# A change to a kernel

A Trainium2 kernel in raw Bass. Each change is traced through the code before it is run; then its result is given, and at the end why.

## The inputs

From the reference program:

~~~python
kernel_name = 'mk_seq_preln_d1_jaxref_r4_8678d0'
_drawn_inputs = setup_inputs
def setup_inputs(seed: int=0):
    np.random.seed(seed)
    _w = jnp.asarray
    def _L0_attn_setup():
        import math
        import jax, jax.numpy as jnp
        import numpy as np
        N_HEADS = 8
        EPS = 1e-05
        key = jax.random.key(seed)
        ks = jax.random.split(key, 5)
        B, L, D = (4, 512, 256)
        w_scale = 0.02
        return {'x': jax.random.normal(ks[0], (B, L, D), dtype=jnp.float32), 'Wq': jax.random.normal(ks[1], (D, D), dtype=jnp.float32) * w_scale, 'Wk': jax.random.normal(ks[2], (D, D), dtype=jnp.float32) * w_scale, 'Wv': jax.random.normal(ks[3], (D, D), dtype=jnp.float32) * w_scale, 'Wo': jax.random.normal(ks[4], (D, D), dtype=jnp.float32) * w_scale, 'gn_weight': jnp.ones((D,), dtype=jnp.float32), 'gn_bias': jnp.zeros((D,), dtype=jnp.float32)}
    _L0_attn_in = _L0_attn_setup()
    def _L0_ffn_setup():
        import jax, jax.numpy as jnp
        import numpy as np
        MAX_VAL = 100.0
        key = jax.random.key(seed)
        k1, k2, k3 = jax.random.split(key, 3)
        B, S, D_IN, D_OUT = (4, 2048, 256, 256)
        x = jax.random.normal(k1, (B, S, D_IN), dtype=jnp.float32)
        weights = jax.random.normal(k2, (D_OUT, D_IN), dtype=jnp.float32)
        scale = jnp.ones((D_OUT,), dtype=jnp.float32)
        bias = jax.random.normal(k3, (D_OUT,), dtype=jnp.float32)
        return {'x': x, 'weights': weights, 'scale': scale, 'bias': bias}
    _L0_ffn_in = _L0_ffn_setup()
    _d = {'L0_attn_x': _L0_attn_in['x'], 'L0_attn_Wq': _L0_attn_in['Wq'], 'L0_attn_Wk': _L0_attn_in['Wk'], 'L0_attn_Wv': _L0_attn_in['Wv'], 'L0_attn_Wo': _L0_attn_in['Wo'], 'L0_attn_gn_weight': _L0_attn_in['gn_weight'], 'L0_attn_gn_bias': _L0_attn_in['gn_bias'], 'L0_ffn_weights': _L0_ffn_in['weights'], 'L0_ffn_scale': _L0_ffn_in['scale'], 'L0_ffn_bias': _L0_ffn_in['bias']}
    _x0 = _d['L0_attn_x']
    _d['L0_attn_x'] = jax.random.normal(jax.random.fold_in(jax.random.key(seed), 1), (8, 512, 256), dtype=_x0.dtype)
    del _x0
    return _d
def setup_inputs(seed=0):
    import zlib
    import numpy as np
    out = dict(_drawn_inputs(seed))
    spreads = {'L0_attn_gn_weight': (1.0, 0.2),
     'L0_attn_gn_bias': (0.0, 0.298),
     'L0_ffn_scale': (1.0, 0.2)}
    factors = {}
    for name, (base, spread) in spreads.items():
        noise = np.random.default_rng([zlib.crc32(name.encode()), seed]).standard_normal(out[name].shape)
        drawn = base * np.exp(spread * noise) if base else spread * noise
        out[name] = jnp.asarray(drawn.astype(out[name].dtype))
    for name, factor in factors.items():
        out[name] = (out[name] * factor).astype(out[name].dtype)
    return out
~~~

## The kernel

This version passes the check below. Parts that the changes do not touch are left out, as marked.

~~~python
from contextlib import ExitStack
import numpy as np
import concourse.bass as bass
from concourse import mybir
F32 = mybir.dt.float32
F16 = mybir.dt.float16
ALU = mybir.AluOpType
ACT = mybir.ActivationFunctionType
P = 128
B = 8
L = 512
D = 256
H = 8
DH = D // H
KC = D // P
HG = P // DH
NT = L // P
EPS = 1e-5
MAX_VAL = 100.0
class Seq:
    def __init__(self, offset, turn=None):
        self.offset, self.turn = offset, turn
        self.parity = offset % 2
    def __add__(self, k):
        return Seq(self.offset + k, self.turn)
    def count(self, each, more=0):
        fixed = self.offset * each + more
        return fixed if self.turn is None else self.turn * (2 * each) + fixed
    def same_parity_count(self, each, more=0):
        fixed = self.offset // 2 * each + more
        return fixed if self.turn is None else self.turn * each + fixed
    def is_(self, n):
        return self.turn is None and self.offset == n
def build(nc, x, wq_n, wk_n, wv_n, wo_t, ffn_t, columns, decay_q, decay_k, squares, out):
    x_v = x.rearrange("b (j p) c -> b p j c", p=P)
    out_v = out.rearrange("b (j p) c -> b p j c", p=P)
    halves = lambda w: w.rearrange("(k p) n -> p k n", p=P)
    with ExitStack() as ctx:
        def sb(name, shape, dt=F32):
            return ctx.enter_context(nc.sbuf_tensor(name, shape, dt))
        def sem(name):
            return ctx.enter_context(nc.semaphore(name))
# ... lines 43 to 61 left out
        wsign = sb("wsign", [P, KC, D], F16)
        cols = sb("cols", [P, 4, KC])
# ... lines 64 to 66 left out
        ident, causal, same_head, head_avg = (sq[:, n, :] for n in range(4))
        neg_half = sb("neg_half", [P, NT])
# ... lines 69 to 86 left out
        gm = sb("gm", [P, KC])
# ... lines 88 to 92 left out
        gz = sb("gz", [P, KC])
        gve = sb("gve", [P, KC])
        grs = sb("grs", [P, KC])
        gscale = sb("gscale", [P, KC])
        gms = sb("gms", [P, KC])
        gbias = sb("gbias", [P, KC])
        yn = sb("yn", [P, KC, L])
        yh = sb("yh", [P, KC, L], F16)
        yl = sb("yl", [P, KC, L], F16)
        x1 = [sb(f"x1_{p}", [P, NT, D]) for p in range(2)]
        st2 = sb("st2", [P, NT, 6])
        mv2 = sb("mv2", [P, NT, 2])
        nm2 = sb("nm2", [P, NT])
        ve2 = sb("ve2", [P, NT])
        rs2 = sb("rs2", [P, NT])
        nb2 = sb("nb2", [P, NT])
        xn2 = sb("xn2", [P, NT, D])
        hi = sb("hi", [P, KC, L], F16)
        lo = sb("lo", [P, KC, L], F16)
        fT = sb("fT", [P, KC, L])
        clipped = sb("clipped", [P, KC, L])
        res = [sb(f"res{p}", [P, NT, D]) for p in range(2)]
        ps = ctx.enter_context(nc.psum_tensor("ps", [P, 8, 512], F32))
        Y, STATE, MISC = 4, 6, 7
        w_in, squares_in, tables_in = sem("w_in"), sem("squares_in"), sem("tables_in")
        x_in = [sem(f"x_in{p}") for p in range(2)]
        stored = [sem(f"stored{p}") for p in range(2)]
# ... lines 120 to 125 left out
        xnT_ps, q_ps, k_ps, v_ps = sem("xnT_ps"), sem("q_ps"), sem("k_ps"), sem("v_ps")
        gn_ps, wo_ps, ktok_ps = sem("gn_ps"), sem("wo_ps"), sem("ktok_ps")
        scores_ps = sem("scores_ps")
        state_ps = sem("state_ps")
        y_ps = sem("y_ps")
        xn2T_ps, ffn_ps, back_ps = sem("xn2T_ps"), sem("ffn_ps"), sem("back_ps")
        aggr1, ln1_st = sem("aggr1"), sem("ln1_st")
        q_sb, k_sb = sem("q_sb"), sem("k_sb")
        gn_st = sem("gn_st")
        x1_sb = sem("x1_sb")
        aggr2, ln2_st = sem("aggr2"), sem("ln2_st")
        masked = sem("masked")
        state_sb = sem("state_sb")
        xl_sb, yh_sb, yl_sb = sem("xl_sb"), sem("yh_sb"), sem("yl_sb")
        lo_sb, clip_sb = sem("lo_sb"), sem("clip_sb")
        xh_sb, v_sb, yn_sb, ktok_sb = sem("xh_sb"), sem("v_sb"), sem("yn_sb"), sem("ktok_sb")
        hi_sb, fT_sb = sem("hi_sb"), sem("fT_sb")
        const_ok, x_copied = sem("const_ok"), sem("x_copied")
        rs1_ok, xn_ok, grs_ok, rs2_ok, nb2_ok, xn2_ok, res_ok = (
            sem(n) for n in ("rs1_ok", "xn_ok", "grs_ok", "rs2_ok", "nb2_ok", "xn2_ok", "res_ok"))
        xn2b_ok = sem("xn2b_ok")
        UNITS = NT * KC
        GN_STEPS = 16
        UNIT = 1024.0
        FITS = 2.0 ** 14
        FREE = 1
        N_W = 3 * 16
        def steps(eng, step):
            step(Seq(0), True)
            with eng.Fori(0, (B - 2) // 2) as r:
                odd = Seq(1, r)
                step(odd, True)
                step(odd + 1, True)
            step(Seq(B - 1), True, last=True)
            step(Seq(B), False, last=True)
        block = ctx.enter_context(nc.Block())
        def xn_bank(s, kc):
            return MISC if s.is_(0) and kc == 1 else STATE
        @block.sync
        def _(sp):
            def load_x(s):
                if not s.is_(1):
                    sp.wait_ge(xn_ok, (s + -1).count(1))
                    sp.wait_ge(x_copied, (s + -1).count(1))
                sp.dma_start(xs[s.parity][:, :, :], x_v[s.count(1)]).then_inc(x_in[s.parity], 16)
            sp.dma_start(xs[0][:, :, :], x_v[0]).then_inc(x_in[0], 16)
            rows = lambda w: w.rearrange("(g p) n -> p g n", p=P)
            sp.dma_start(wn[0][:, :, :], rows(wq_n)).then_inc(weight_in[0], 16)
            sp.dma_start(wn[1][:, :, :], rows(wk_n)).then_inc(weight_in[1], 16)
            sp.dma_start(sq[:, :, :], squares.rearrange("n p m -> p n m")).then_inc(squares_in, 16)
            sp.dma_start(wn[2][:, :, :], rows(wv_n)).then_inc(weight_in[2], 16)
            sp.dma_start(dq[:, :, :], halves(decay_q)).then_inc(tables_in, 16)
            sp.dma_start(dk[:, :, :], halves(decay_k)).then_inc(tables_in, 16)
            for sbuf, dram in ((cols, columns), (wo, halves(wo_t)), (wf, halves(ffn_t))):
                sp.dma_start(sbuf[:, :, :], dram).then_inc(w_in, 16)
            sp.dma_start(xs[1][:, :, :], x_v[1]).then_inc(x_in[1], 16)
            def step(cur, has_cur, last=False):
                if cur.is_(0):
                    return
                if not last:
                    load_x(cur + 1)
            steps(sp, step)
            for p in range(2):
                sp.wait_ge(stored[p], 16 * (B // 2) + FREE)
        @block.tensor
        def _(pe):
            def xn_transposes(s, kc):
                if kc == 0:
                    pe.wait_ge(xn_ok, s.count(1, 1))
                elif not s.is_(0):
                    pe.wait_ge(xl_sb, s.count(2, 1))
                for j in range(NT):
                    mm = pe.transpose(ps[:, xn_bank(s, kc), j * P:(j + 1) * P], xn[:, j, kc * P:(kc + 1) * P], ident)
                mm.then_inc(xnT_ps, 1)
            PARTS = ((0, 0), (0, 1), (1, 0))
            def project_qk(s, m, bank, done, g, kcs=range(KC)):
                for kc in kcs:
                    if m == 0 and g == 0:
                        pe.wait_ge(xl_sb, s.count(2, kc + 1))
                    for n, (pw, px) in enumerate(PARTS):
                        mm = pe.matmul(ps[:, bank + g, :], w16T[m][:, pw, kc, g * P:(g + 1) * P],
                                       (xh, xl)[px][:, kc, :], start=(kc == 0 and n == 0),
                                       stop=(kc == KC - 1 and n == len(PARTS) - 1))
                if kc == KC - 1:
                    mm.then_inc(done, 1)
            def project_v(s, half):
                bank = (MISC, STATE)[half]
                for j in range(2):
                    t, n = 2 * half + j, 0
                    for px, pw in PARTS:
                        for kc in range(KC):
                            mm = pe.matmul(ps[:, bank, j * D:(j + 1) * D], (xh, xl)[px][:, kc, t * P:(t + 1) * P],
                                           w16T[2][:, pw, kc, :], start=(n == 0), stop=(n == 3 * KC - 1))
                            n += 1
                mm.then_inc(v_ps, 1)
            def out_projection(s, half):
                for j in range(2):
                    t, n = 2 * half + j, 0
                    for py, pw in PARTS:
                        for kc in range(KC):
                            mm = pe.matmul(ps[:, Y + half, j * D:(j + 1) * D], (yh, yl)[py][:, kc, t * P:(t + 1) * P],
                                           wo16[:, pw, kc, :], start=(n == 0), stop=(n == 3 * KC - 1))
                            n += 1
                mm.then_inc(wo_ps, 1)
            def k_transposes(s, half):
                for j in range(2):
                    c = 2 * half + j
                    for g in range(KC):
                        mm = pe.transpose(ps[:, 2 + half, j * D + g * P:j * D + (g + 1) * P],
                                          kT[:, g, c * P:(c + 1) * P], ident)
                mm.then_inc(ktok_ps, 1)
            def scores(s, u):
                c, g = divmod(u, KC)
                for h in range(HG):
                    if u and h % 2 == 0:
                        pe.wait_ge(masked, s.count(2 * UNITS, 2 * u - 1 + h // 2))
                    rows = slice(h * DH, (h + 1) * DH)
                    mm = pe.matmul(ps[:, h, 0:P], kT[rows, g, c * P:(c + 1) * P], qT[rows, g, c * P:(c + 1) * P],
                                   start=True, stop=True)
                    if h % 2:
                        mm.then_inc(scores_ps, 1)
            def update_state(s, c):
                if c == 0:
                    pe.wait_ge(v_sb, s.count(2, 2))
                    pe.wait_ge(ktok_sb, s.count(2, 1))
                else:
                    pe.wait_ge(state_sb, s.count(3, c))
                for g in range(KC):
                    mm = pe.matmul(ps[:, STATE, g * P:(g + 1) * P], ktok[:, c, g * P:(g + 1) * P],
                                   v[:, c, g * P:(g + 1) * P], start=(c == 0 and g == 0), stop=(c == NT - 2),
                                   skip_group_check=True)
                mm.then_inc(state_ps, 1)
# ... lines 258 to 271 left out
            def xn2_transposes(s, kc):
                if kc == 0:
                    pe.wait_ge(xn2_ok, s.count(1, 1 + FREE))
                    pe.wait_ge(xn2b_ok, s.count(1, 1))
                for j in range(NT):
                    mm = pe.transpose(ps[:, MISC, j * P:(j + 1) * P], xn2[:, j, kc * P:(kc + 1) * P], ident)
                mm.then_inc(xn2T_ps, 1)
            def ffn(s, o):
                n = 0
                for part in (hi, lo):
                    for kc in range(KC):
                        mm = pe.matmul(ps[:, MISC, :], wsign[:, kc, o * P:(o + 1) * P], part[:, kc, :],
                                       start=(n == 0), stop=(n == 2 * KC - 1))
                        n += 1
                mm.then_inc(ffn_ps, 1)
            def back_transposes(s, half):
                for j in range(2):
                    t = 2 * half + j
                    for o in range(KC):
                        mm = pe.transpose(ps[:, MISC, j * D + o * P:j * D + (o + 1) * P],
                                          clipped[:, o, t * P:(t + 1) * P], ident)
                mm.then_inc(back_ps, 1)
            def second_half(s, n):
                if n == 0:
                    xn2_transposes(s, 0)
                elif n == 1:
                    pe.wait_ge(lo_sb, s.count(2, 1))
                    xn2_transposes(s, 1)
                elif n == 2:
                    pe.wait_ge(lo_sb, s.count(2, 2))
                    ffn(s, 0)
                elif n == 3:
                    pe.wait_ge(fT_sb, s.count(2, 1))
                    ffn(s, 1)
                elif n == 4:
                    pe.wait_ge(clip_sb, s.count(2, 2))
                    back_transposes(s, 0)
                elif n == 5:
                    pe.wait_ge(res_ok, s.count(2, 1 + FREE))
                    back_transposes(s, 1)
            def step(cur, has_cur, last=False):
                has_prev = not cur.is_(0)
                prev = cur + -1
                if has_cur:
                    if cur.is_(0):
                        pe.wait_ge(wT_sb, 2)
                    for g in range(KC):
                        project_qk(cur, 1, 2, k_ps, g)
                    if cur.is_(0):
                        pe.wait_ge(wT_sb, 3)
                    if has_prev and not cur.is_(1):
                        pe.wait_ge(res_ok, prev.count(2, FREE))
                    project_v(cur, 0)
                    if has_prev:
                        pe.wait_ge(gn_st, prev.count(GN_STEPS, 11))
                    project_v(cur, 1)
                    pe.wait_ge(k_sb, cur.count(2, 2))
                    for half in range(2):
                        k_transposes(cur, half)
                if has_prev:
                    if cur.is_(1):
                        pe.wait_ge(wo_ok, 1)
                    pe.wait_ge(yl_sb, prev.count(2, 2))
                    out_projection(prev, 0)
                if has_cur:
                    pe.wait_ge(q_sb, cur.count(2, 2))
                    pe.wait_ge(ktok_sb, cur.count(2, 2))
                    scores(cur, 0)
                if has_prev:
                    out_projection(prev, 1)
                if not has_cur:
                    pe.wait_ge(res_ok, prev.count(2, FREE))
                    for n in range(6):
                        second_half(prev, n)
                    return
                update_state(cur, 0)
                for u in range(UNITS):
                    c, g = divmod(u, KC)
                    if u + 1 < UNITS:
                        scores(cur, u + 1)
                    if u >= 4 and has_prev:
                        second_half(prev, u - 4)
                    pe.wait_ge(masked, cur.count(2 * UNITS, 2 * u + 2))
                    if has_prev and c == 0:
                        pe.wait_ge(x1_sb, prev.count(2, 1 + g))
                    outputs(cur, u)
                    if g == 0 and 0 < c < NT - 1:
                        update_state(cur, c)
                    if u in (5, 6) and not last:
                        if u == 5:
                            pe.wait_ge(state_sb, cur.count(3, 3))
                        xn_transposes(cur + 1, u - 5)
                if not last:
                    project_qk(cur + 1, 0, 0, q_ps, 0)
                if has_prev:
                    second_half(prev, 4)
                if not last:
                    project_qk(cur + 1, 0, 0, q_ps, 1, (0,))
                pe.wait_ge(gn_st, cur.count(GN_STEPS, 6))
                pe.matmul(ps[:, STATE, 0:KC], head_avg, gm[:, :], start=True, stop=True).then_inc(gn_ps, 1)
                if not last:
                    project_qk(cur + 1, 0, 0, q_ps, 1, (1,))
                if has_prev:
                    second_half(prev, 5)
                pe.wait_ge(gn_st, cur.count(GN_STEPS, 10))
                pe.matmul(ps[:, STATE, 0:KC], head_avg, gz[:, :], start=True, stop=True).then_inc(gn_ps, 1)
            def weight_transposes(m):
                if m == 2:
                    pe.wait_ge(wT_sb, 1)
                pe.wait_ge(w16_ok, m + 1)
                bank = ps[:, Y + m % 2, :].bitcast(F16).rearrange("p (h k d) -> p h k d", h=2, k=KC)
                for part in range(2):
                    for kc in range(KC):
                        for g in range(KC):
                            mm = pe.transpose(bank[:, part, kc, g * P:(g + 1) * P],
                                              w16[m][:, part, g, kc * P:(kc + 1) * P], ident16[:, :])
                mm.then_inc(wT_ps, 1)
            pe.wait_ge(squares_in, 16)
            for kc in range(KC):
# ... lines 391 to 400 left out
        def _(dve):
# ... lines 402 to 420 left out
            def ln2_tile(s, j):
                dve.wait_ge(x1_sb, s.count(2, 1 + j // 2))
                if j == 0 and not s.is_(0):
                    dve.wait_ge(xn2_ok, s.count(1, FREE))
                    dve.wait_ge(xn2T_ps, s.count(2, FREE))
                ln_tile(j, x1[s.parity], st2, aggr2)
            def ln2_sums(s):
                ln_sums(s, st2, mv2, nm2, ve2, aggr2, ln2_st)
            def decayed(s, g, bank, seen, table, dst, done):
                dve.wait_ge(seen, s.count(2, g + 1))
                dve.tensor_tensor(dst[:, g, :], ps[:, bank + g, :], table[:, g, :], ALU.mult).then_inc(done, 1)
            def gn_row(s, g):
                dve.wait_ge(y_ps, s.count(2, g + 1))
                dve.bn_stats(gst[:, g, :], ps[:, Y + g, :]).then_inc(gn_st, 1)
            def gn_rows(s):
                dve.wait_ge(gn_st, s.count(GN_STEPS, 2))
                dve.memset(dve_gate[:, :], 0.0)
                for g in range(KC):
                    dve.bn_aggr(gmv[:, g, :], gst[:, g, :]).then_inc(gn_st, 1)
                dve.wait_ge(gn_st, s.count(GN_STEPS, 4))
                dve.tensor_tensor(gm[:, :], gmv[:, :, 0], unscale[:, 2, :], ALU.mult).then_inc(gn_st, 1)
                dve.tensor_tensor(gv[:, :], gmv[:, :, 1], unscale_v2[:, :], ALU.mult).then_inc(gn_st, 1)
            def gn_deviation(s):
                dve.wait_ge(gn_ps, s.count(2, 1))
                dve.tensor_tensor(gdev[:, :], ps[:, STATE, 0:KC], gm[:, :], ALU.subtract).then_inc(gn_st, 1)
                dve.tensor_copy(gmean[:, :], ps[:, STATE, 0:KC]).then_inc(gn_st, 1)
                dve.wait_ge(gn_st, s.count(GN_STEPS, 8))
                dve.tensor_tensor(gdev2[:, :], gdev[:, :], gdev[:, :], ALU.mult).then_inc(gn_st, 1)
                dve.wait_ge(gn_st, s.count(GN_STEPS, 9))
                dve.tensor_tensor(gz[:, :], gdev2[:, :], gv[:, :], ALU.add).then_inc(gn_st, 1)
            def gn_variance(s):
                dve.wait_ge(gn_ps, s.count(2, 2))
                dve.tensor_scalar(gve[:, :], ps[:, STATE, 0:KC], EPS, None, ALU.add).then_inc(gn_st, 1)
            def gn_affine(s):
                dve.wait_ge(grs_ok, s.count(1, 1))
                dve.tensor_tensor(ga[:, :], grs[:, :], gn_cols[:, 0, :], ALU.mult).then_inc(gn_st, 1)
                dve.wait_ge(gn_st, s.count(GN_STEPS, 12))
                dve.tensor_tensor(gscale[:, :], ga[:, :], unscale[:, 2, :], ALU.mult).then_inc(gn_st, 1)
                dve.tensor_tensor(gms[:, :], gmean[:, :], ga[:, :], ALU.mult).then_inc(gn_st, 1)
                dve.wait_ge(gn_st, s.count(GN_STEPS, 14))
                dve.tensor_tensor(gbias[:, :], gn_cols[:, 1, :], gms[:, :], ALU.subtract).then_inc(gn_st, 2)
            def split_yn(s, g):
                dve.wait_ge(yh_sb, s.count(2, g + 1))
                dve.tensor_tensor(yl[:, g, :], yn[:, g, :], yh[:, g, :], ALU.subtract).then_inc(yl_sb, 1)
            def residual(s, half):
                dve.wait_ge(wo_ps, s.count(2, half + 1))
                if half == 0:
                    dve.wait_ge(x_copied, s.count(1, 1))
                j = slice(2 * half, 2 * half + 2)
                dve.scalar_tensor_tensor(x1[s.parity][:, j, :], ps[:, Y + half, :].rearrange("p (j c) -> p j c", j=2),
                                         out_scale[:, :], x1[s.parity][:, j, :], ALU.mult, ALU.add).then_inc(x1_sb, 1)
            def mask(s, u):
                for pair in range(2):
                    dve.wait_ge(scores_ps, s.count(2 * UNITS, 2 * u + pair + 1))
                    dve.tensor_tensor(probs[u % 2][:, 2 * pair:2 * pair + 2, :], ps[:, 2 * pair:2 * pair + 2, 0:P],
                                      causal.rearrange("p (a t) -> p a t", a=1).broadcast_to([P, 2, P]),
                                      ALU.mult).then_inc(masked, 1)
            def copy_state(s, c):
                dve.wait_ge(state_ps, s.count(3, c + 1))
                dve.tensor_tensor(state[c % 2][:, :, :], ps[:, STATE, 0:KC * P].rearrange("p (g n) -> p g n", g=KC),
                                  same_head.rearrange("p (a t) -> p a t", a=1).broadcast_to([P, KC, P]),
                                  ALU.mult).then_inc(state_sb, 1)
            def xn_low(s, kc):
                dve.wait_ge(xh_sb, s.count(2, kc + 1))
                dve.tensor_tensor(xl[:, kc, :], ps[:, xn_bank(s, kc), :], xh[:, kc, :], ALU.subtract).then_inc(xl_sb, 1)
            def low_part(s, kc):
                dve.wait_ge(hi_sb, s.count(2, kc + 1))
                dve.tensor_tensor(lo[:, kc, :], ps[:, MISC, :], hi[:, kc, :], ALU.subtract).then_inc(lo_sb, 1)
            def clip(s, o):
                dve.wait_ge(fT_sb, s.count(2, o + 1))
                dve.tensor_scalar(clipped[:, o, :], fT[:, o, :], MAX_VAL, -MAX_VAL, ALU.min, ALU.max).then_inc(clip_sb, 1)
            def add_ffn(s, half):
                dve.wait_ge(back_ps, s.count(2, half + 1))
                if half == 0 and not s.is_(0):
                    dve.wait_ge(stored[s.parity], s.same_parity_count(16, FREE))
                j = slice(2 * half, 2 * half + 2)
                dve.tensor_tensor(res[s.parity][:, j, :], ps[:, MISC, :].rearrange("p (j c) -> p j c", j=2),
                                  x1[s.parity][:, j, :], ALU.add).then_inc(res_ok, 1)
            chain = [0]
            def after(ins):
                chain[0] += 1
                ins.then_inc(set_up, 1)
                dve.wait_ge(set_up, chain[0])
            def output_weights(part):
                if part == 0:
                    dve.wait_ge(w_in, N_W)
# ... lines 507 to 523 left out
                elif part == 2:
# ... lines 525 to 527 left out
                                             ALU.mult, ALU.subtract)
                    after(dve.tensor_scalar(wpos[:, :, :], wf[:, :, :], 0.0, 2.0, ALU.is_ge, ALU.mult))
                    dve.tensor_scalar(wsign[:, :, :], wpos[:, :, :], -1.0, None, ALU.add).then_inc(wo_ok, 1)
            def step(cur, has_cur, last=False):
                has_prev = not (cur.is_(0))
                prev = cur + -1
                if has_cur:
                    decayed(cur, 0, 0, q_ps, dq, qT, q_sb)
                if has_prev:
                    gn_affine(prev)
                if has_cur:
                    decayed(cur, 1, 0, q_ps, dq, qT, q_sb)
                if has_cur:
# ... lines 541 to 547 left out
                if not last:
                    ln1_tiles(cur + 1, range(NT))
                    ln1_sums(cur + 1)
                if cur.is_(0):
                    output_weights(0)
                if has_prev:
                    residual(prev, 0)
                    ln2_tile(prev, 0)
                if not has_cur:
                    ln2_tile(prev, 1)
                    residual(prev, 1)
                    ln2_tile(prev, 2)
                    ln2_tile(prev, 3)
                    ln2_sums(prev)
                    low_part(prev, 0)
                    low_part(prev, 1)
                    for o in range(KC):
                        clip(prev, o)
                    for half in range(2):
                        add_ffn(prev, half)
                    return
                for u in range(UNITS):
                    mask(cur, u)
                    if cur.is_(0) and u in (2, 4):
                        output_weights(u // 2)
                    if u in (1, 3):
                        copy_state(cur, u // 2)
                    if has_prev:
                        if u == 0:
                            residual(prev, 1)
                            ln2_tile(prev, 1)
                        if u in (1, 2):
                            ln2_tile(prev, u + 1)
                        if u == 2:
                            ln2_sums(prev)
                        if u in (5, 6):
                            low_part(prev, u - 5)
                    if u == 5:
                        copy_state(cur, 2)
                    if u == 6 and not last:
                        xn_low(cur + 1, 0)
                if has_prev:
                    clip(prev, 0)
                if not last:
                    xn_low(cur + 1, 1)
                gn_row(cur, 0)
                if has_prev:
                    clip(prev, 1)
                gn_row(cur, 1)
                gn_rows(cur)
                if has_prev:
# ... lines 599 to 647 left out
            for table, m in ((dq, 0), (dk, 1)):
                for g in range(KC):
                    ins = dve.tensor_scalar(table[:, g, :], table[:, g, :], unscale[:, m, g:g + 1], None, ALU.mult)
            ins.then_inc(tables_ok, 1)
            dve.wait_ge(tables_ok, 1)
            steps(dve, step)
        @block.scalar
        def _(act):
            def copy_xh(s, kc):
                act.wait_ge(xnT_ps, s.count(2, kc + 1))
                act.copy(xh[:, kc, :], ps[:, xn_bank(s, kc), :]).then_inc(xh_sb, 1)
            def step(cur, has_cur, last=False):
                has_prev = not (cur.is_(0))
                prev = cur + -1
                if has_prev:
                    act.wait_ge(gn_st, prev.count(GN_STEPS, GN_STEPS))
                    for g in range(KC):
                        act.activation(yn[:, g, :], ps[:, Y + g, :], ACT.Identity, bias=gbias[:, g:g + 1],
                                       scale=gscale[:, g:g + 1]).then_inc(yn_sb, 1)
                        act.wait_ge(yn_sb, prev.count(2, g + 1))
                        act.copy(yh[:, g, :], yn[:, g, :]).then_inc(yh_sb, 1)
                if has_cur:
                    for half in range(2):
                        act.wait_ge(v_ps, cur.count(2, half + 1))
                        act.copy(v[:, 2 * half:2 * half + 2, :],
                                 ps[:, (MISC, STATE)[half], :].rearrange("p (j c) -> p j c", j=2)).then_inc(v_sb, 1)
                    for half in range(2):
                        act.wait_ge(ktok_ps, cur.count(2, half + 1))
                        act.copy(ktok[:, 2 * half:2 * half + 2, :],
                                 ps[:, 2 + half, :].rearrange("p (j c) -> p j c", j=2)).then_inc(ktok_sb, 1)
                    act.wait_ge(x_in[cur.parity], cur.same_parity_count(16, 16))
                    act.copy(x1[cur.parity][:, :, :], xs[cur.parity][:, :, :]).then_inc(x_copied, 1)
                if cur.is_(0):
                    act.wait_ge(w_in, N_W)
                    act.wait_ge(wo_factor_ok, 1)
                    act.activation(wo16[:, 0, :, :], wo[:, :, :], ACT.Identity, scale=wo_factor[:, :]).then_inc(wo_hi, 1)
                if has_prev:
                    act.wait_ge(nb2_ok, prev.count(1, 1))
                    if not prev.is_(0):
                        act.wait_ge(xn2T_ps, prev.count(2, FREE))
                    for j in range(NT // 2, NT):
                        ins = act.activation(xn2[:, j, :], x1[prev.parity][:, j, :], ACT.Identity,
                                             bias=nb2[:, j:j + 1], scale=rs2[:, j:j + 1])
                    ins.then_inc(xn2b_ok, 1)
                    for kc in range(KC):
                        act.wait_ge(xn2T_ps, prev.count(2, kc + 1 + FREE))
                        act.copy(hi[:, kc, :], ps[:, MISC, :]).then_inc(hi_sb, 1)
                for o in range(KC):
                    if not last:
                        copy_xh(cur + 1, o)
                    if has_prev:
                        act.wait_ge(ffn_ps, prev.count(2, o + 1))
                        act.activation(fT[:, o, :], ps[:, MISC, :], ACT.Identity, bias=cols[:, 3, o:o + 1],
                                       scale=cols[:, 2, o:o + 1]).then_inc(fT_sb, 1)
                if has_prev:
                    act.wait_ge(res_ok, prev.count(2, 2 + FREE))
                    act.dma_start(out_v[prev.count(1)], res[prev.parity][:, :, :]).then_inc(stored[prev.parity], 16)
            def weight_high(m):
                act.wait_ge(rowinv_ok, m + 1)
                for g in range(KC):
                    ins = act.activation(w16[m][:, 0, g, :], wn[m][:, g, :], ACT.Identity, scale=rowinv[:, m, g:g + 1])
                ins.then_inc(w16_hi, 1)
            def copy_wT(m):
                act.wait_ge(wT_ps, m + 1)
                act.copy(w16T[m][:, :, :, :].rearrange("p h k d -> p (h k d)"),
                         ps[:, Y + m % 2, :].bitcast(F16)).then_inc(wT_sb, 1)
# ... lines 714 to 723 left out
        def _(pool):
# ... lines 725 to 728 left out
            def norm1(s):
                pool.wait_ge(ln1_st, s.count(2, 2))
                pool.tensor_tensor(rs1[:, :], ve1[:, :], neg_half[:, :], ALU.pow).then_inc(rs1_ok, 1)
                if s.is_(0):
                    return
                pool.wait_ge(rs1_ok, s.count(1, 1))
                pool.wait_ge(xnT_ps, s.count(2))
                pool.tensor_tensor(pool_gate[:, :], neg_half[:, 0:1], neg_half[:, 0:1], ALU.add)
                for j in range(NT):
                    ins = pool.tensor_scalar(xn[:, j, :], xs[s.parity][:, j, :], nm1[:, j:j + 1], rs1[:, j:j + 1],
                                             ALU.add, ALU.mult)
                ins.then_inc(xn_ok, 1)
            def norm2(s):
# ... lines 742 to 747 left out
                for j in range(NT // 2):
                    ins = pool.tensor_scalar(xn2[:, j, :], x1[s.parity][:, j, :], nm2[:, j:j + 1], rs2[:, j:j + 1],
                                             ALU.add, ALU.mult)
                ins.then_inc(xn2_ok, 1)
            def step(cur, has_cur, last=False):
                has_prev = not (cur.is_(0))
                prev = cur + -1
                if has_prev:
                    pool.wait_ge(gn_st, prev.count(GN_STEPS, 11))
                    pool.tensor_tensor(grs[:, :], gve[:, :], neg_half[:, 0:KC], ALU.pow).then_inc(grs_ok, 1)
                if not last:
                    norm1(cur + 1)
                if has_prev:
                    norm2(prev)
            norm1(Seq(0))
            pool.wait_ge(reach_ok, 1)
            pool.partition_all_reduce(reach_all[:, :], reach[:, 0:2], P, bass.bass_isa.ReduceOp.max).then_inc(reach_max, 1)
            steps(pool, step)
def constants():
# ... lines 767 to 777 left out
def by_partition(vectors):
    return np.stack(vectors).reshape(len(vectors), KC, P).transpose(2, 0, 1)
def kernel(**inputs):
# ... lines 781 to 795 left out
    aps = [nc.dram_tensor(k, v.shape, _mybir.dt.from_np(v.dtype), kind="ExternalInput").ap() for k, v in given.items()]
    res = nc.dram_tensor("res_out", given["x"].shape, _mybir.dt.from_np(given["x"].dtype), kind="ExternalOutput").ap()
# ... lines 798 to 801 left out
~~~

## The check

Each version is built for the chip and then run in the instruction-level simulator with its race detector on. The run must end, and the outputs must be finite and agree with the reference within bounds. A version can fail by a data race, a semaphore race, a deadlock, NaN or inf, wrong values, a read of memory that it has not written, or a refusal by the build. The simulator fills memory that was never written with NaN and refuses most reads of bytes that still belong to an earlier tile.

## Change 1, to the kernel above

~~~diff
--- before.py
+++ after.py
@@ -132,6 +132,7 @@
         aggr1, ln1_st = sem("aggr1"), sem("ln1_st")
         q_sb, k_sb = sem("q_sb"), sem("k_sb")
         gn_st = sem("gn_st")
+        last_yn, last_yh = sem("last_yn"), sem("last_yh")
         x1_sb = sem("x1_sb")
         aggr2, ln2_st = sem("aggr2"), sem("ln2_st")
         masked = sem("masked")
@@ -159,6 +160,9 @@
             step(Seq(B - 1), True, last=True)
             step(Seq(B), False, last=True)
         block = ctx.enter_context(nc.Block())
+        LAST = Seq(B - 1)
+        tokens = lambda half: slice(half * L // 2, (half + 1) * L // 2)
+        LAST_WO, LAST_XN2T, LAST_FFN, LAST_BACK = (0, 1), (2, 3), (Y, Y + 1), (STATE, MISC)
         def xn_bank(s, kc):
             return MISC if s.is_(0) and kc == 1 else STATE
         @block.sync
@@ -185,8 +189,12 @@
                 if not last:
                     load_x(cur + 1)
             steps(sp, step)
+            for half in range(2):
+                sp.wait_ge(res_ok, LAST.count(2, half + 1 + FREE))
+                j = slice(2 * half, 2 * half + 2)
+                sp.dma_start(out_v[B - 1][:, j, :], res[LAST.parity][:, j, :]).then_inc(stored[LAST.parity], 16)
             for p in range(2):
-                sp.wait_ge(stored[p], 16 * (B // 2) + FREE)
+                sp.wait_ge(stored[p], 16 * (B // 2 + (p == LAST.parity)) + FREE)
         @block.tensor
         def _(pe):
             def xn_transposes(s, kc):
@@ -218,12 +226,12 @@
                                            w16T[2][:, pw, kc, :], start=(n == 0), stop=(n == 3 * KC - 1))
                             n += 1
                 mm.then_inc(v_ps, 1)
-            def out_projection(s, half):
+            def out_projection(s, half, bank):
                 for j in range(2):
                     t, n = 2 * half + j, 0
                     for py, pw in PARTS:
                         for kc in range(KC):
-                            mm = pe.matmul(ps[:, Y + half, j * D:(j + 1) * D], (yh, yl)[py][:, kc, t * P:(t + 1) * P],
+                            mm = pe.matmul(ps[:, bank, j * D:(j + 1) * D], (yh, yl)[py][:, kc, t * P:(t + 1) * P],
                                            wo16[:, pw, kc, :], start=(n == 0), stop=(n == 3 * KC - 1))
                             n += 1
                 mm.then_inc(wo_ps, 1)
@@ -284,11 +292,11 @@
                                        start=(n == 0), stop=(n == 2 * KC - 1))
                         n += 1
                 mm.then_inc(ffn_ps, 1)
-            def back_transposes(s, half):
+            def back_transposes(s, half, bank=MISC):
                 for j in range(2):
                     t = 2 * half + j
                     for o in range(KC):
-                        mm = pe.transpose(ps[:, MISC, j * D + o * P:j * D + (o + 1) * P],
+                        mm = pe.transpose(ps[:, bank, j * D + o * P:j * D + (o + 1) * P],
                                           clipped[:, o, t * P:(t + 1) * P], ident)
                 mm.then_inc(back_ps, 1)
             def second_half(s, n):
@@ -309,7 +317,46 @@
                 elif n == 5:
                     pe.wait_ge(res_ok, s.count(2, 1 + FREE))
                     back_transposes(s, 1)
+            def head_averages(s, n):
+                pe.wait_ge(gn_st, s.count(GN_STEPS, (6, 10)[n]))
+                pe.matmul(ps[:, STATE, 0:KC], head_avg, (gm, gz)[n][:, :], start=True, stop=True).then_inc(gn_ps, 1)
+            def last_xn2_transposes(half):
+                pe.wait_ge(xn2_ok, LAST.count(1, half + 1 + FREE))
+                for kc in range(KC):
+                    for j in range(2):
+                        mm = pe.transpose(ps[:, LAST_XN2T[half], (2 * kc + j) * P:(2 * kc + j + 1) * P],
+                                          xn2[:, 2 * half + j, kc * P:(kc + 1) * P], ident)
+                mm.then_inc(xn2T_ps, 1)
+            def last_ffn(half):
+                pe.wait_ge(lo_sb, LAST.count(2, half + 1))
+                for o in range(KC):
+                    n = 0
+                    for part in (hi, lo):
+                        for kc in range(KC):
+                            mm = pe.matmul(ps[:, LAST_FFN[half], o * D:(o + 1) * D], wsign[:, kc, o * P:(o + 1) * P],
+                                           part[:, kc, tokens(half)], start=(n == 0), stop=(n == 2 * KC - 1))
+                            n += 1
+                mm.then_inc(ffn_ps, 1)
+            def last_back_transposes(half):
+                pe.wait_ge(clip_sb, LAST.count(2, half + 1))
+                if half == 0:
+                    pe.wait_ge(gn_st, LAST.count(GN_STEPS, 11))
+                else:
+                    pe.wait_ge(res_ok, LAST.count(2, FREE))
+                back_transposes(LAST, half, LAST_BACK[half])
+            def finish_last():
+                for half in range(2):
+                    pe.wait_ge(yl_sb, LAST.count(2, half + 1))
+                    out_projection(LAST, half, LAST_WO[half])
+                last_xn2_transposes(0)
+                last_ffn(0)
+                last_xn2_transposes(1)
+                last_back_transposes(0)
+                last_ffn(1)
+                last_back_transposes(1)
             def step(cur, has_cur, last=False):
+                if not has_cur:
+                    return finish_last()
                 has_prev = not cur.is_(0)
                 prev = cur + -1
                 if has_cur:
@@ -332,24 +379,19 @@
                     if cur.is_(1):
                         pe.wait_ge(wo_ok, 1)
                     pe.wait_ge(yl_sb, prev.count(2, 2))
-                    out_projection(prev, 0)
+                    out_projection(prev, 0, Y)
                 if has_cur:
                     pe.wait_ge(q_sb, cur.count(2, 2))
                     pe.wait_ge(ktok_sb, cur.count(2, 2))
                     scores(cur, 0)
                 if has_prev:
-                    out_projection(prev, 1)
-                if not has_cur:
-                    pe.wait_ge(res_ok, prev.count(2, FREE))
-                    for n in range(6):
-                        second_half(prev, n)
-                    return
+                    out_projection(prev, 1, Y + 1)
                 update_state(cur, 0)
                 for u in range(UNITS):
                     c, g = divmod(u, KC)
                     if u + 1 < UNITS:
                         scores(cur, u + 1)
-                    if u >= 4 and has_prev:
+                    if u >= 4 and has_prev and not (u == 7 and last):
                         second_half(prev, u - 4)
                     pe.wait_ge(masked, cur.count(2 * UNITS, 2 * u + 2))
                     if has_prev and c == 0:
@@ -361,20 +403,22 @@
                         if u == 5:
                             pe.wait_ge(state_sb, cur.count(3, 3))
                         xn_transposes(cur + 1, u - 5)
-                if not last:
-                    project_qk(cur + 1, 0, 0, q_ps, 0)
-                if has_prev:
+                if last:
+                    second_half(prev, 3)
+                    head_averages(cur, 0)
+                    head_averages(cur, 1)
                     second_half(prev, 4)
-                if not last:
-                    project_qk(cur + 1, 0, 0, q_ps, 1, (0,))
-                pe.wait_ge(gn_st, cur.count(GN_STEPS, 6))
-                pe.matmul(ps[:, STATE, 0:KC], head_avg, gm[:, :], start=True, stop=True).then_inc(gn_ps, 1)
-                if not last:
-                    project_qk(cur + 1, 0, 0, q_ps, 1, (1,))
-                if has_prev:
                     second_half(prev, 5)
-                pe.wait_ge(gn_st, cur.count(GN_STEPS, 10))
-                pe.matmul(ps[:, STATE, 0:KC], head_avg, gz[:, :], start=True, stop=True).then_inc(gn_ps, 1)
+                    return
+                project_qk(cur + 1, 0, 0, q_ps, 0)
+                if has_prev:
+                    second_half(prev, 4)
+                project_qk(cur + 1, 0, 0, q_ps, 1, (0,))
+                head_averages(cur, 0)
+                project_qk(cur + 1, 0, 0, q_ps, 1, (1,))
+                if has_prev:
+                    second_half(prev, 5)
+                head_averages(cur, 1)
             def weight_transposes(m):
                 if m == 2:
                     pe.wait_ge(wT_sb, 1)
@@ -462,12 +506,12 @@
             def split_yn(s, g):
                 dve.wait_ge(yh_sb, s.count(2, g + 1))
                 dve.tensor_tensor(yl[:, g, :], yn[:, g, :], yh[:, g, :], ALU.subtract).then_inc(yl_sb, 1)
-            def residual(s, half):
+            def residual(s, half, bank):
                 dve.wait_ge(wo_ps, s.count(2, half + 1))
                 if half == 0:
                     dve.wait_ge(x_copied, s.count(1, 1))
                 j = slice(2 * half, 2 * half + 2)
-                dve.scalar_tensor_tensor(x1[s.parity][:, j, :], ps[:, Y + half, :].rearrange("p (j c) -> p j c", j=2),
+                dve.scalar_tensor_tensor(x1[s.parity][:, j, :], ps[:, bank, :].rearrange("p (j c) -> p j c", j=2),
                                          out_scale[:, :], x1[s.parity][:, j, :], ALU.mult, ALU.add).then_inc(x1_sb, 1)
             def mask(s, u):
                 for pair in range(2):
@@ -489,13 +533,63 @@
             def clip(s, o):
                 dve.wait_ge(fT_sb, s.count(2, o + 1))
                 dve.tensor_scalar(clipped[:, o, :], fT[:, o, :], MAX_VAL, -MAX_VAL, ALU.min, ALU.max).then_inc(clip_sb, 1)
-            def add_ffn(s, half):
+            def add_ffn(s, half, bank=MISC):
                 dve.wait_ge(back_ps, s.count(2, half + 1))
                 if half == 0 and not s.is_(0):
                     dve.wait_ge(stored[s.parity], s.same_parity_count(16, FREE))
                 j = slice(2 * half, 2 * half + 2)
-                dve.tensor_tensor(res[s.parity][:, j, :], ps[:, MISC, :].rearrange("p (j c) -> p j c", j=2),
+                dve.tensor_tensor(res[s.parity][:, j, :], ps[:, bank, :].rearrange("p (j c) -> p j c", j=2),
                                   x1[s.parity][:, j, :], ALU.add).then_inc(res_ok, 1)
+            def last_y(half):
+                dve.tensor_scalar(yn[:, 1, tokens(half)], ps[:, Y + 1, tokens(half)], gscale[:, 1:2], gbias[:, 1:2],
+                                  ALU.mult, ALU.add).then_inc(last_yn, 1)
+                dve.wait_ge(last_yn, half + 1)
+                dve.tensor_copy(yh[:, 1, tokens(half)], yn[:, 1, tokens(half)]).then_inc(last_yh, 1)
+                dve.wait_ge(last_yh, half + 1)
+                dve.wait_ge(yh_sb, LAST.count(2, half + 1))
+                dve.tensor_tensor(yl[:, :, tokens(half)], yn[:, :, tokens(half)], yh[:, :, tokens(half)],
+                                  ALU.subtract).then_inc(yl_sb, 1)
+            def last_ln2_sums(half):
+                residual(LAST, half, LAST_WO[half])
+                j = slice(2 * half, 2 * half + 2)
+                for t in (2 * half, 2 * half + 1):
+                    ln2_tile(LAST, t)
+                dve.wait_ge(aggr2, LAST.count(2 * NT, 4 * half + 2))
+                for t in (2 * half, 2 * half + 1):
+                    dve.bn_aggr(mv2[:, t, :], st2[:, t, :]).then_inc(aggr2, 1)
+                dve.wait_ge(aggr2, LAST.count(2 * NT, 4 * half + 4))
+                dve.tensor_scalar(ve2[:, j], mv2[:, j, 1], EPS, None, ALU.add).then_inc(ln2_st, 1)
+                dve.tensor_scalar(nm2[:, j], mv2[:, j, 0], -1.0, None, ALU.mult).then_inc(ln2_st, 1)
+            def last_norm2(half):
+                dve.wait_ge(rs2_ok, LAST.count(1, half + 1))
+                for t in (2 * half, 2 * half + 1):
+                    ins = dve.tensor_scalar(xn2[:, t, :], x1[LAST.parity][:, t, :], nm2[:, t:t + 1], rs2[:, t:t + 1],
+                                            ALU.add, ALU.mult)
+                ins.then_inc(xn2_ok, 1)
+            def last_low(half):
+                dve.wait_ge(hi_sb, LAST.count(2, half + 1))
+                dve.tensor_tensor(lo[:, :, tokens(half)],
+                                  ps[:, LAST_XN2T[half], :].rearrange("p (k t) -> p k t", k=KC),
+                                  hi[:, :, tokens(half)], ALU.subtract).then_inc(lo_sb, 1)
+            def last_clip(half):
+                dve.wait_ge(fT_sb, LAST.count(2, half + 1))
+                dve.tensor_scalar(clipped[:, :, tokens(half)], fT[:, :, tokens(half)], MAX_VAL, -MAX_VAL,
+                                  ALU.min, ALU.max).then_inc(clip_sb, 1)
+            def finish_last():
+                gn_affine(LAST)
+                last_y(0)
+                last_y(1)
+                add_ffn(LAST + -1, 1)
+                last_ln2_sums(0)
+                last_norm2(0)
+                last_ln2_sums(1)
+                last_low(0)
+                last_norm2(1)
+                last_clip(0)
+                last_low(1)
+                add_ffn(LAST, 0, LAST_BACK[0])
+                last_clip(1)
+                add_ffn(LAST, 1, LAST_BACK[1])
             chain = [0]
             def after(ins):
                 chain[0] += 1
@@ -531,6 +625,8 @@
             def step(cur, has_cur, last=False):
                 has_prev = not (cur.is_(0))
                 prev = cur + -1
+                if not has_cur:
+                    return finish_last()
                 if has_cur:
                     decayed(cur, 0, 0, q_ps, dq, qT, q_sb)
                 if has_prev:
@@ -551,21 +647,8 @@
                 if cur.is_(0):
                     output_weights(0)
                 if has_prev:
-                    residual(prev, 0)
+                    residual(prev, 0, Y)
                     ln2_tile(prev, 0)
-                if not has_cur:
-                    ln2_tile(prev, 1)
-                    residual(prev, 1)
-                    ln2_tile(prev, 2)
-                    ln2_tile(prev, 3)
-                    ln2_sums(prev)
-                    low_part(prev, 0)
-                    low_part(prev, 1)
-                    for o in range(KC):
-                        clip(prev, o)
-                    for half in range(2):
-                        add_ffn(prev, half)
-                    return
                 for u in range(UNITS):
                     mask(cur, u)
                     if cur.is_(0) and u in (2, 4):
@@ -574,7 +657,7 @@
                         copy_state(cur, u // 2)
                     if has_prev:
                         if u == 0:
-                            residual(prev, 1)
+                            residual(prev, 1, Y + 1)
                             ln2_tile(prev, 1)
                         if u in (1, 2):
                             ln2_tile(prev, u + 1)
@@ -586,10 +669,19 @@
                         copy_state(cur, 2)
                     if u == 6 and not last:
                         xn_low(cur + 1, 0)
-                if has_prev:
+                if last:
+                    gn_row(cur, 0)
+                    gn_row(cur, 1)
+                    gn_rows(cur)
                     clip(prev, 0)
-                if not last:
-                    xn_low(cur + 1, 1)
+                    gn_deviation(cur)
+                    clip(prev, 1)
+                    gn_variance(cur)
+                    add_ffn(prev, 0)
+                    return
+                if has_prev:
+                    clip(prev, 0)
+                xn_low(cur + 1, 1)
                 gn_row(cur, 0)
                 if has_prev:
                     clip(prev, 1)
@@ -656,9 +748,31 @@
             def copy_xh(s, kc):
                 act.wait_ge(xnT_ps, s.count(2, kc + 1))
                 act.copy(xh[:, kc, :], ps[:, xn_bank(s, kc), :]).then_inc(xh_sb, 1)
+            def store(s):
+                act.wait_ge(res_ok, s.count(2, 2 + FREE))
+                act.dma_start(out_v[s.count(1)], res[s.parity][:, :, :]).then_inc(stored[s.parity], 16)
+            def finish_last():
+                act.wait_ge(gn_st, LAST.count(GN_STEPS, GN_STEPS))
+                for half in range(2):
+                    act.activation(yn[:, 0, tokens(half)], ps[:, Y, tokens(half)], ACT.Identity, bias=gbias[:, 0:1],
+                                   scale=gscale[:, 0:1]).then_inc(yn_sb, 1)
+                    act.wait_ge(yn_sb, LAST.count(2, half + 1))
+                    act.copy(yh[:, 0, tokens(half)], yn[:, 0, tokens(half)]).then_inc(yh_sb, 1)
+                store(LAST + -1)
+                for half in range(2):
+                    act.wait_ge(xn2T_ps, LAST.count(2, half + 1 + FREE))
+                    act.copy(hi[:, :, tokens(half)],
+                             ps[:, LAST_XN2T[half], :].rearrange("p (k t) -> p k t", k=KC)).then_inc(hi_sb, 1)
+                    act.wait_ge(ffn_ps, LAST.count(2, half + 1))
+                    for o in range(KC):
+                        ins = act.activation(fT[:, o, tokens(half)], ps[:, LAST_FFN[half], o * D:(o + 1) * D],
+                                             ACT.Identity, bias=cols[:, 3, o:o + 1], scale=cols[:, 2, o:o + 1])
+                    ins.then_inc(fT_sb, 1)
             def step(cur, has_cur, last=False):
                 has_prev = not (cur.is_(0))
                 prev = cur + -1
+                if not has_cur:
+                    return finish_last()
                 if has_prev:
                     act.wait_ge(gn_st, prev.count(GN_STEPS, GN_STEPS))
                     for g in range(KC):
@@ -699,9 +813,8 @@
                         act.wait_ge(ffn_ps, prev.count(2, o + 1))
                         act.activation(fT[:, o, :], ps[:, MISC, :], ACT.Identity, bias=cols[:, 3, o:o + 1],
                                        scale=cols[:, 2, o:o + 1]).then_inc(fT_sb, 1)
-                if has_prev:
-                    act.wait_ge(res_ok, prev.count(2, 2 + FREE))
-                    act.dma_start(out_v[prev.count(1)], res[prev.parity][:, :, :]).then_inc(stored[prev.parity], 16)
+                if has_prev and not last:
+                    store(prev)
             def weight_high(m):
                 act.wait_ge(rowinv_ok, m + 1)
                 for g in range(KC):
@@ -757,7 +870,12 @@
                     pool.tensor_tensor(grs[:, :], gve[:, :], neg_half[:, 0:KC], ALU.pow).then_inc(grs_ok, 1)
                 if not last:
                     norm1(cur + 1)
-                if has_prev:
+                if not has_cur:
+                    for half in range(2):
+                        j = slice(2 * half, 2 * half + 2)
+                        pool.wait_ge(ln2_st, LAST.count(2, 2 * half + 2))
+                        pool.tensor_tensor(rs2[:, j], ve2[:, j], neg_half[:, j], ALU.pow).then_inc(rs2_ok, 1)
+                elif has_prev:
                     norm2(prev)
             norm1(Seq(0))
             pool.wait_ge(reach_ok, 1)
~~~

### Trace

1. Hunks in order.
 - New semaphores `last_yn`, `last_yh`. New names `LAST = Seq(7)` (parity 1), `tokens` (0:256, 256:512) and banks `LAST_WO` 0,1, `LAST_XN2T` 2,3, `LAST_FFN` 4,5, `LAST_BACK` 6,7.
 - SP: two half stores of image 7 from `res[1]`, with a final wait raised for parity 1.
 - PE: `out_projection` and `back_transposes` take a bank. `head_averages`, `last_*` and `finish_last` are new. The tail of step 7 is reordered and the old drain removed.
 - DVE: `residual` and `add_ffn` take a bank. `last_y`, `last_ln2_sums`, `last_norm2`, `last_low`, `last_clip` and `finish_last` are new. The step 7 tail is reordered.
 - ACT: `store` and `finish_last` are new, and the store of image 6 moves into the last step.
 - Pool: two half `rs2` computations in the last step.

2. Store counts. `stored[1]` starts at FREE = 1. Stores of images 1, 3, 5 bring it to 49, and two halves to 81. SP waits for 16*(4+1)+1 = 81. `stored[0]` gets images 0, 2, 4, 6, so 65, which matches 16*4+1. Could DVE's wait in `add_ffn(LAST, 0)` be met by the new stores? It asks for 3*16+1 = 49, and SP's stores are issued only after `res_ok` reaches 16, which that same `add_ffn` produces. The wait is met only by the older stores.

3. `res_ok` starts at 1. `add_ffn(6,0)` gives 14, which `second_half(6,5)` awaits. `add_ffn(6,1)` gives 15, awaited by `last_back_transposes(1)` and by `store(LAST + -1)` as 12+2+1. Image 7 gives 16 and 17, which SP awaits in turn. Each half store reads a half that is complete.

4. Step 7 tail, looking for a cycle. PE runs `second_half(6,3)` (fT_sb 13), then `head_averages(7,0)` (gn_st 118). DVE supplies 118 in `gn_rows` before any clip, then clips output 0, then needs gn_ps 15 from PE. PE depends for fT_sb only on ACT, which depends on ffn(0), already issued. DVE reaches gn_st 122 within `gn_deviation`, PE issues the second average, and `clip(6,1)` meets fT_sb 14. `second_half(6,4)` meets clip_sb 14 and yields back_ps for `add_ffn(6,0)`. No cycle appears.

5. Last step, LayerNorm counts. `aggr2` base is 56. Two statistics give 58, two aggregates 60, then 62 and 64; the waits 4*half+2 and 4*half+4 agree. `ln2_st` base 14: two increments per half, so 16 and 18, as Pool waits. `rs2_ok` is awaited at 8 and 9. The body of `norm2` is left out, so its one increment per image is not printed. `xn2_ok` 9 and 10 match `LAST.count(1, half+1+FREE)`. `nm2` reaches `last_norm2` ordered through `ln2_st`, then Pool, then `rs2_ok`.

6. Bank reuse.
 - Banks 0 to 3 were last read by `mask(7, ·)` on DVE; PE writes them after `yl_sb` 15, incremented later by DVE. The k transposes in banks 2,3 were read by ACT much earlier.
 - Banks 4,5 are read by ACT and DVE respectively for yn. `last_ffn(0)` waits `lo_sb`, which follows `hi_sb` on ACT, itself after ACT's reads, and DVE's own reads in `last_y(1)`.
 - Bank 6 was last read by `gn_variance`; the wait for gn_st 123 (`LAST.count(GN_STEPS, 11)`) covers it. Bank 7 was last read by `add_ffn(6,1)`; res_ok 15 covers it.
 - In `last_ffn` the second `start` in one bank comes after the first group is complete, so the cleared bits described by the Trainium skill, "PSUM — Partial Sum Buffer", do not lose a sum.

7. SBUF overwrites. `yh` and `yl` of image 6 were read by `out_projection(6, ·)`, whose `wo_ps` DVE awaited before gn_st advanced. `xn2` is guarded by xn2T_ps 15 in `ln2_tile(LAST, 0)`. `clipped` is guarded by back_ps in `add_ffn(6,1)`, ahead of `last_clip(0)`. `fT`, `hi` and `lo` follow PE's xn2T_ps and ffn_ps in order. These close.

8. The yn split. ACT writes `yn[:, 0, half]` and `yh[:, 0, half]`, raising yh_sb to 15 and 16. DVE writes row 1 and waits `last_yn`, `last_yh` and `yh_sb` before the subtraction into `yl`. Shapes are [128, 2, 256] throughout. Within the row the chain is guarded.

9. What does the first instruction of `last_y(0)` read? It is `dve.tensor_scalar(yn[:, 1, ...], ps[:, Y + 1, ...], gscale[:, 1:2], gbias[:, 1:2], ...)`. On DVE the instruction directly before it is the end of `gn_affine(LAST)`: `dve.tensor_tensor(gbias[:, :], gn_cols[:, 1, :], gms[:, :], ALU.subtract).then_inc(gn_st, 2)`. The gn_st values of image 7 (base 112): ga 124, gscale 125, gms 126, gbias 128. The last DVE wait is `s.count(GN_STEPS, 14)` = 126, which covers `gscale` but not `gbias`.

10. Does something else order them? `finish_last` calls `gn_affine(LAST)` then `last_y(0)` with nothing between. `last_y` begins with the read; its first wait, on `last_yn`, comes after. Only ACT waits for 128, in its own `finish_last`. `yh_sb`, which would imply 128, is awaited by DVE later in the function. Before the change `gbias` was read by ACT alone, behind its 128 wait; DVE is a new reader.

11. Does queue order suffice? The Trainium skill, "VectorE: DVE Perf Modes", says the drain does not make a same-engine read after write safe, and that a [P,1] result used as the next operation's scalar operand was read stale. The kernel's own style agrees: `gn_affine` waits gn_st 124 before reading `ga`, and 126 before reading `gms`, both DVE-written. The exception it describes for an intervening DVE operation does not apply to `last_y(0)`. The stale value would be image 6's bias, finite, so no NaN comes from it.

12. Remaining operands: `ps[:, Y + 1]` as a single PSUM input with SBUF output is legal for DVE, Pool touches only SBUF, and SP's DMA reads SBUF. No other gap shows in the printed lines.

13. Weighing: counts, banks and waits elsewhere agree, with no cycle. The unguarded write and read of `gbias` on DVE exists on every schedule and is met before the outputs are compared. The forecast is a data race on `gbias` between the end of `gn_affine(LAST)` and `last_y(0)`, with wrong values only behind it.

Verdict before the run: it fails with a data race (chance of passing: 5 in 100).

### Result

The version failed with a data race.

~~~text
RaceCondition: Single-core race (core 0)
READ(gbias) without proper synchronization with prior op WRITE(gbias) which is DVE instruction #598, but this READ is only synchronized with DVE instructions through #597.
Prior Instruction I-1905 : DVE TensorTensor out=[dt.float32@gbias_set:[[2, 128], [1, 2]]] in=[dt.float32@gn_cols_set+2:[[4, 128], [1, 2]], dt.float32@gms_set:[[2, 128], [1, 2]]] op=AluOpType.subtract  update:S[gn_st]+=2
Current Instruction I-1906 : DVE TensorScalarPtr out=[dt.float32@yn_set+512:[[1024, 128], [1, 256]]] in=[dt.float32@ps_set+2560:[[4096, 128], [1, 256]], dt.float32@gscale_set+1:[[2, 128], [1, 1]], dt.float32@gbias_set+1:[[2, 128], [1, 1]]] op0=AluOpType.mult reverse0=False op1=AluOpType.add reverse1=False apply_transpose=False is_tensor_scalar_addr=False is_scalar_tensor_tensor=False is_tensor_tensor_scan=False negate_second_output=False  update:S[last_yn]++1
~~~

## Trying a fix

Steps 9 and 10 found this fault: I-1905, DVE #598, writes `gbias`, and I-1906 opens `last_y(0)` synchronized only through #597, the `gms` write counted at 126. A DVE wait for `gn_st` 128 is missing; after `gn_affine(LAST)` one serves both halves.

~~~diff
--- before.py
+++ after.py
@@ -578,4 +578,5 @@
             def finish_last():
                 gn_affine(LAST)
+                dve.wait_ge(gn_st, LAST.count(GN_STEPS, GN_STEPS))
                 last_y(0)
                 last_y(1)
~~~

For image 7 the wait asks for 7*16+16 = 128, which only the `gbias` instruction's increment of 2 reaches, so both scalar operands are complete before `last_y(0)`. That instruction stands ahead of the wait and needs nothing after it, so no deadlock arises. The remaining risk is a second race in the new tail, hidden by this early stop; the printed waits on `xn2`, `rs2`, `hi` and the banks recount cleanly. Chance of passing: 88 in 100.

The patched version passed the check.

The pass confirms the added wait: no second fault showed in the new tail. The patched version was not run on a chip. The patch cures the fault and keeps the whole change, giving up only the start of `last_y(0)` ahead of the `gbias` completion; the top of `last_y` would serve too. In the forecast, "recount cleanly" leans on left-out lines for the base of `rs2_ok` and the starting values of `xn2_ok`, `xn2T_ps` and `res_ok`.

## Why change 1 failed

The rule is the one that the Trainium skill states on its page "VectorE: DVE Perf Modes": the drain does not make a same-engine read after write safe. A `[P,1]` result of `tensor_reduce`, used with no semaphore as the next operation's scalar operand, was measured stale there in every trial, so a chip would likely use the previous image's bias. Before the change the printed reader was on ACT, protected by its wait for `prev.count(GN_STEPS, GN_STEPS)`.

The trace in hindsight. The forecast of a data race was right, and for the real cause: steps 9 to 11 decided it. Two statements are false. One is in step 8, "Shapes are [128, 2, 256] throughout". The writes to row 1 of `yn` and `yh`, and to row 0 on ACT, are [128, 256]; only the subtraction into `yl` is [128, 2, 256]. The other is in step 5, "The body of `norm2` is left out": only its first lines are left out, and its loop with `ins.then_inc(xn2_ok, 1)` is printed. Step 5 did rest on left-out lines for the base of `rs2_ok`, for the starting value of `xn2_ok` and for the increments in `ln_tile` and `ln_sums`, and steps 2 and 3 for the starting values of `stored` and `res_ok`. The patched version, which differs only by the wait, settles in the simulator the doubts of steps 2 to 8 on counts, banks and cycles.

To carry over. When a change moves a reader of an operand onto the engine that writes it, check that the new reader is still ordered after the write's completion, by a wait for its increment, by one that implies it or by an explicit drain, because the old reader's cross-engine wait does not move with it and DVE queue order does not replace it.
